# A change to a kernel

A Trainium2 kernel in raw Bass. Each change is traced through the code before it is run; then its result is given, and at the end why.

## The inputs

From the reference program:

~~~python
kernel_name = 'mk_gnn_ffn_d1_gnn_r8_ab3d14'
~~~

The reference program's inputs, by name, type and shape:

~~~text
x: float32 [12500, 256]
src: int32 [212500]
dst: int32 [212500]
L0_gnn_W: float32 [256, 256]
L0_gnn_att_src: float32 [4, 64]
L0_gnn_att_dst: float32 [4, 64]
L0_gnn_bias: float32 [256]
L0_gnn_ln_gamma: float32 [256]
L0_gnn_ln_beta: float32 [256]
L0_ffn_Wr: float32 [256, 8]
L0_ffn_br: float32 [8]
L0_ffn_W1: float32 [8, 256, 512]
L0_ffn_b1: float32 [8, 512]
L0_ffn_W2: float32 [8, 512, 256]
L0_ffn_b2: float32 [8, 256]
L0_ffn_gamma: float32 [256]
L0_ffn_beta: float32 [256]
~~~

## The kernel

This version passes the check below. Parts that the changes do not touch are left out, as marked.

~~~python
from contextlib import ExitStack
import math
import concourse.bass as bass
from concourse import mybir
F32 = mybir.dt.float32
BF16 = mybir.dt.bfloat16
I32 = mybir.dt.int32
U32 = mybir.dt.uint32
ALU = mybir.AluOpType
ACT = mybir.ActivationFunctionType
X = mybir.AxisListType.X
P = 128
TILES = 14
CUTS = (8, 11)
ACT_TILES = 2
CHUNK = TILES * P
ROWS_RING = 4
NEG_SLOPE, LN_EPS, DEN_EPS = 0.2, 1e-5, 1e-16
ROOT_SEED = 1597463007.0
BIG = 1e30
CAPACITY_FACTOR = 1.25
GROUP = 512
def sizes(N, E):
    chunks = -(-E // CHUNK)
    steps = chunks + N // P + 1 + 1
    steps += 1 - steps % 2
    blocks = -(-(N + 3 * P) // P)
    blocks = -(-blocks // ROWS_RING) * ROWS_RING
    groups = -(-N // GROUP)
    return chunks, steps, blocks, groups
class At:
    def __init__(self, k, mul, off):
        self.k, self.mul, self.off = k, mul, off
    def number(self, lead=0):
        return self.k * self.mul + (self.off + lead)
    def slot(self, lead=0):
        return (self.off + lead) % self.mul
    def landed(self, dmas, lead=0):
        return self.k * (16 * dmas) + 16 * dmas * ((self.off + lead) // self.mul + 1)
class Ticks:
    def __init__(self, sem, names, back):
        self.sem, self.names, self.back, self.at = sem, names.split(), back, 0
        assert len(set(self.names)) == len(self.names)
    def mark(self, name, ins):
        assert self.names[self.at % len(self.names)] == name, (name, self.names[self.at % len(self.names)])
        self.at += 1
        ins.then_inc(self.sem, 1)
    def value(self, name, at, lead=0):
        n = len(self.names)
        return at.k * (n * at.mul) + ((at.off + lead + self.back) * n + self.names.index(name) + 1)
    def wait(self, eng, name, at, lead=0):
        eng.wait_ge(self.sem, self.value(name, at, lead))
    def skip(self, eng, names, at):
        i = self.names.index(names[0])
        assert self.names[i:i + len(names)] == list(names) and self.at % len(self.names) == i
        eng.wait_ge(self.sem, self.value(names[0], at) - 1)
        eng.sem_inc(self.sem, len(names))
        self.at += len(names)
    def credit(self, eng, ahead=()):
        full = self.back - bool(ahead)
        self.at = self.names.index(ahead[0]) if ahead else 0
        eng.sem_inc(self.sem, len(self.names) * full + self.at)
    def rest(self, eng, ahead, then=None):
        n, a = self.names.index(then[0]) if then else len(self.names), self.at
        assert self.names[a - len(ahead):a] == list(ahead)
        if a < n:
            eng.wait_ge(self.sem, len(self.names) * (self.back - 1) + a)
            eng.sem_inc(self.sem, n - a)
        self.at = n if then else 0
def build(nc, x, src_t, dst, W, att_src, att_dst, g_bias, g_gamma, g_beta, Wr, br, W1, b1, W2, b2,
          f_gamma, f_beta, out, N, E):
    D = x.shape[1]
    H, C = att_src.shape
    NE, _, F = W1.shape
    KD, KF = D // P, F // P
    chunks, STEPS, BLOCKS, GROUPS = sizes(N, E)
    HC1 = H * (C + 1)
    ONE, AS, AD = HC1, HC1 + 1, HC1 + 1 + H
    TW = AD + H
    R5 = 1 + H
    SR = R5 * TILES
    SHIFT, HAS = HC1, HC1 + H
    AW = HAS + 1
    SCHED = 256
    assert STEPS + 3 <= SCHED and SR <= P and D == H * C
    QB = GROUP // P
    XO_ROWS = (GROUPS + 1) * GROUP
    with ExitStack() as ctx:
        def sb(name, shape, dt=F32):
            return ctx.enter_context(nc.sbuf_tensor(name, shape, dt))
        def sem(name):
            return ctx.enter_context(nc.semaphore(name))
        bank = [ctx.enter_context(nc.psum_tensor(f"bank{i}", [P, 512], F32)) for i in range(8)]
        table = nc.dram_tensor("table", [BLOCKS * P, TW], F32, kind="Internal").ap()
        x_mid = nc.dram_tensor("x_mid", [XO_ROWS, D], F32, kind="Internal").ap()
        sched = nc.dram_tensor("sched", [2, SCHED], I32, kind="Internal").ap()
# ... lines 97 to 112 left out
        y1 = sb("y1", [P, ROWS_RING, 2])
# ... lines 114 to 129 left out
        rows = sb("rows", [P, 2, TILES, TW])
        msg = sb("msg", [P, 2, TILES, HC1])
        oh = sb("oh", [P, 2, TILES, P])
        oh_b = sb("oh_b", [P, 2, TILES, P], BF16)
        ohT = sb("ohT", [P, 2, TILES, P], BF16)
        wcur = sb("wcur", [P, 2, 2])
        node = sb("node", [P, 2])
        sel = sb("sel", [P, 2])
        mask = sb("mask", [P, 2])
        newseg = sb("newseg", [SR, 2, P + 1])
        pen = sb("pen", [SR, 2, P])
        asrc = sb("asrc", [P, SR])
# ... lines 142 to 150 left out
        adsh = sb("adsh", [P, 2, 2 * H])
        adsh_p = sb("adsh_p", [P, 3, 2 * H], BF16)
        adsh_r = sb("adsh_r", [P, 2 * H])
        edge_v = sb("edge_v", [P, TILES, 2 * H])
        ze = sb("ze", [P, TILES, H])
        le = sb("le", [P, TILES, H])
        we = sb("we", [P, 2, TILES, H])
        acc = sb("acc", [P, AW])
        carry = sb("carry", [1, AW])
        r_t = sb("r_t", [1, 1])
        r_m = sb("r_m", [1, 2, H])
        r_d = sb("r_d", [1, 2 * H])
        r_f = sb("r_f", [1, 2 * H])
        r_c = sb("r_c", [1, HC1])
        zs = sb("zs", [P, H])
        ws = sb("ws", [P, H])
        num = sb("num", [P, HC1])
        rden = sb("rden", [P, H])
# ... lines 169 to 171 left out
        ln2 = sb("ln2", [P, 4])
        m_lhs = sb("m_lhs", [P, 2])
        x_o = sb("x_o", [P, 2, D + 1])
# ... lines 175 to 216 left out
        s_setup = sem("s_setup")
        s_once = sem("s_once")
        s_exp = sem("s_exp")
        s_granted = sem("s_granted")
        s_dve_held = sem("s_dve_held")
        s_sp_held = sem("s_sp_held")
        p1_pe = Ticks(sem("p1_pe"), "xT rows", 4)
        p1_dve = Ticks(sem("p1_dve"), "stats mv xT", 4)
        p1_act = Ticks(sem("p1_act"), "ln rstd rows logits", 4)
        MSGS = [f"msg{i}" for i in range((TILES - ACT_TILES) // 2)]
        dve2 = Ticks(sem("dve2"), """
            wcur* r_t newseg* r_sc node* r_mn pen* r_d1 r_d SEL MASK RUNMAX self_z LASTMAX self_l ohT*
            LAST_HI accshift LAST_R LAST_MID mergedshift LAST_LO merged self_d
            NODE_V num0 NOHAS num1 MTILE num2 MNODE num3 AD MAXSELF den ZN rden SHIFT
            biased0 HI biased1 REST MID biased2 LO biased3 st mv EDGE_V gam ZE LE D DMIN
            normed msg0 xmid msg1 st_m msg2 mv_m mu """ + " ".join(MSGS[3:]) + " lhs", 3)
        act2 = Ticks(sem("act2"), "asrc acc rexp carried wself oh_b* carry oh* ln1 y1 we msgs ln2 y2", 3)
        pe2 = Ticks(sem("pe2"), "agg0 lT agg1 lastT agg router nodemax turned* carry expand", 3)
        sp2 = Ticks(sem("sp2"), "stored", 3)
        ROOT = "v vh seed sq0 t0 r0 sq1 t1 r1 sq2 t2 rstd".split()
        DVE3_A = ["st", "mv"] + ROOT + ["xn", "xT"]
        ROOT2 = [n + "'" for n in ROOT]
        HID = [f"h{i}" for i in range(2 * KF)]
# ... lines 240 to 249 left out
        psE = bank[3][:, 0:3 * 2 * H * TILES]
        psA = [bank[i][:, 0:HC1] for i in (4, 5)]
        psC, psZ = bank[6][0:1, 0:AW], bank[7][0:1, 0:D + 1]
# ... lines 253 to 255 left out
        N_ATT = 1 + 4 * KD
        N_WX = N_ATT + KD
        N_LOWS = N_WX + 8
        N_SETUP = N_LOWS + 1 + 2 * 9
        N_WALKED = N_SETUP + 2 + 3
        N_MEAN = N_WALKED + 2
        N_EXP = [N_MEAN + 4, N_MEAN + 13, N_MEAN + 20]
        N_TOP = N_EXP[2] + 3
        N_EXPERT = N_TOP + 5
        WTOP = 9
        block = ctx.enter_context(nc.Block())
        def row(v):
            return v.rearrange("(a d) -> a d", a=1)
        def head_cols(ap):
            return ap.rearrange("p (h c) -> p h c", h=H)
        def over(ap, n):
            return ap.unsqueeze(len(ap.shape)).to_broadcast([*ap.shape, n])
        def hold(eng, counted):
            eng.sem_inc(counted, 1)
        def walk(eng, total, step):
            step(At(0, 2, 0), False)
            with eng.Fori(0, (STEPS - 1) // 2) as k:
                for j in (1, 2):
                    at = At(k, 2, j)
                    with eng.If(at.number() < total):
                        step(at, True)
        def steps_to_run(eng):
            eng.wait_ge(s_sched, 64)
            return eng.value_load(tot_i[0:1, 0:1], min_val=2, max_val=STEPS)
# ... lines 285 to 325 left out
            def load_edges(at, lead):
                slot = at.slot(lead)
                c = sp.value_load(step_tab[0:1, 1, bass.ds(at.number(lead), 1)], min_val=0, max_val=chunks - 1)
                sp.dma_start(idx[slot][:, :], src_t[bass.ds(c * P, P), :]).then_inc(s_idx[slot], 16)
                sp.dma_start(dst_s[:, slot, :], dst.rearrange("(t o e) -> t o e", o=1, e=P)
                             [bass.ds(c * TILES, TILES), :, :].to_broadcast([TILES, R5, P])).then_inc(s_dst[slot], 16)
                sp.dma_start(dst_b[:, slot, :], dst.rearrange("(a e) -> a e", e=CHUNK)
                             [bass.ds(c, 1), :].to_broadcast([P, CHUNK])).then_inc(s_dst[slot], 16)
            def load_window(at, lead):
                slot = at.slot(lead)
                w = sp.value_load(step_tab[0:1, 0, bass.ds(at.number(lead), 1)], min_val=0, max_val=N + P)
                sp.dma_start(tab_w[:, slot, :], table[bass.ds(w, P), :]).then_inc(s_win[slot], 16)
                sp.dma_start(x_w[:, slot, :], x[bass.ds(w, P), :]).then_inc(s_win[slot], 16)
# ... lines 339 to 370 left out
            def load_group(at, lead):
                sp.dma_start(fx[:, at.slot(lead), :, :],
                             x_mid[bass.ds(at.number(lead) * GROUP, GROUP), :].rearrange("(q p) d -> p q d", p=P))\
                  .then_inc(s_fx[at.slot(lead)], 16)
# ... lines 375 to 432 left out
            def gather(at, follows):
                slot = at.slot()
                pool.wait_ge(s_idx[slot], at.landed(1))
                dve2.wait(pool, MSGS[-1], at, -2)
                act2.wait(pool, "msgs", at, -2)
                hold(pool, s_granted)
                for t in range(TILES):
                    pool.indirect_dma_start(rows[:, slot, t, :], None, table,
                                            bass.IndirectOffsetOnAxis(ap=idx[slot][:, t:t + 1], axis=0),
                                            bounds_check=bound, oob_is_err=False).then_inc(s_rows[slot], 16)
            walk(pool, total, gather)
        @block.tensor
        def _(pe):
# ... lines 446 to 450 left out
            def transpose_x(at, lead):
                pe.wait_ge(s_x[at.slot(lead)], at.landed(1, lead))
                p1_dve.wait(pe, "xT", at, lead - 2)
                for k in range(KD):
                    mm = pe.transpose(psX[(at.off + lead) % 2][:, k, :], x_in[:, at.slot(lead), k * P:(k + 1) * P],
                                      ident[:, :])
                p1_pe.mark("xT", mm)
# ... lines 458 to 480 left out
            def turn_one_hots(at, lead):
                dve2.wait(pe, "ohT*", at, lead - 1)
                act2.wait(pe, "oh*", at, lead - 2)
                for t in range(TILES):
                    ps, c = psO[2 * t // TILES], t % (TILES // 2) * P
                    mm = pe.transpose(ps[:, c:c + P], ohT[:, at.slot(lead), t, :], ident_b[:, :])
                pe2.mark("turned*", mm)
            turn_one_hots(At(0, 2, 0), 0)
            pe2.rest(pe, ["turned*"])
            def step(at, follows):
                s, q = at.slot(), at.slot(-1)
                def sums(tiles, name):
                    if not follows:
                        pe2.skip(pe, [name], at)
                        return
                    for t in tiles:
                        if t == 0:
                            act2.wait(pe, "acc", at, -1)
                            act2.wait(pe, "oh*", at, -2)
                        if t == TILES - ACT_TILES:
                            act2.wait(pe, "msgs", at, -1)
                        elif t % 2 == 0 and t // 2 < len(MSGS):
                            dve2.wait(pe, MSGS[t // 2], at, -1)
                        mm = pe.matmul(psA[q], oh[:, q, t, :], msg[:, q, t, :], start=(t == 0), stop=(t == TILES - 1))
                    pe2.mark(name, mm)
                sums(range(0, CUTS[0]), "agg0")
                act2.wait(pe, "asrc", at)
                dve2.wait(pe, "NODE_V", at, -1)
                pe2.mark("lT", pe.matmul(psT, asrc[:, :], ident[:, :], start=True, stop=True))
                sums(range(CUTS[0], CUTS[1]), "agg1")
                dve2.wait(pe, "LASTMAX", at)
                pe2.mark("lastT", pe.matmul(psR, lastmax[:, :], ident[0:SR, 0:SR], start=True, stop=True))
                sums(range(CUTS[1], TILES), "agg")
                if follows:
                    dve2.wait(pe, "lhs", at, -1)
                    pe2.mark("router", pe.matmul(psZ, m_lhs[:, s:s + 1], x_o[:, s, :], start=False, stop=False,
                                                 skip_group_check=True))
                else:
                    pe2.skip(pe, ["router"], at)
                dve2.wait(pe, "LAST_LO", at)
                act2.wait(pe, "oh_b*", at, -1)
                for t in range(TILES):
                    mm = pe.matmul(psM[:, t * 3 * R5:(t + 1) * 3 * R5], oh_b[:, s, t, :],
                                   last_p[:, t, :, :].rearrange("p a r -> p (a r)"), start=True, stop=True)
                pe2.mark("nodemax", mm)
                turn_one_hots(at, 1)
                if follows:
                    dve2.wait(pe, "merged", at)
                    act2.wait(pe, "carry", at, -1)
                    pe2.mark("carry", pe.matmul(psC, sel[:, q:q + 1], acc[:, :], start=True, stop=True))
                else:
                    pe2.skip(pe, ["carry"], at)
                dve2.wait(pe, "LO", at)
                dve2.wait(pe, "EDGE_V", at, -1)
                for t in range(TILES):
                    mm = pe.matmul(psE[:, t * 6 * H:(t + 1) * 6 * H], ohT[:, s, t, :],
# ... lines 537 to 540 left out
            pe.matmul(psZ, num[:, D + 1:D + 2], num[:, 0:D + 1],
                      start=False, stop=False, skip_group_check=True)
            pe.drain().then_inc(s_once, 1)
            pe.wait_ge(s_setup, N_MEAN)
            for k in range(KD):
# ... lines 546 to 552 left out
            pe.wait_ge(s_setup, N_TOP)
            pe.matmul(bank[2][:, 0:2], ones[0:1, :], rt[0:1, WTOP, 0:2], start=True, stop=True).then_inc(s_once, 1)
            pe3.credit(pe, ahead=["xT"])
            def transpose_rows(at, lead):
                dve3.wait(pe, "xn", at, lead - 1)
                dve3.wait(pe, "xT", at, lead - 2)
                for k in range(KD):
                    for q in range(QB):
                        mm = pe.transpose(psF[k][:, q * P:(q + 1) * P],
                                          fxn[:, at.slot(lead), q, k * P:(k + 1) * P], ident[:, :])
                pe3.mark("xT", mm)
# ... lines 564 to 594 left out
        def _(act):
# ... lines 596 to 616 left out
            def copy_one_hots(to, at, lead, name):
                half = TILES // 2
                for i in range(2):
                    ins = act.activation(to[:, at.slot(lead), i * half:(i + 1) * half, :],
                                         psO[i].rearrange("p (t n) -> p t n", n=P), ACT.Copy)
                act2.mark(name, ins)
            def one_hots_b(at, lead):
                pe2.wait(act, "turned*", at, lead - 1)
                copy_one_hots(oh_b, at, lead, "oh_b*")
            def one_hots_f(at, lead):
                pe2.wait(act, "agg", at, lead - 1)
                copy_one_hots(oh, at, lead, "oh*")
# ... lines 629 to 632 left out
            def step(at, follows):
                s, q = at.slot(), at.slot(-1)
                def of_last(name, issue):
                    if follows:
                        act2.mark(name, issue())
                    else:
                        act2.skip(act, [name], at)
                def carried():
                    for h in range(H):
                        ins = act.activation(head_cols(r_c[:, :])[:, h, :], head_cols(carry[:, 0:HC1])[:, h, :],
                                             ACT.Copy, scale=r_f[:, h:h + 1])
                    return ins
                def root(c, var):
                    n = str(c // 2 + 1)
                    of_last("ln" + n, lambda: act.activation(ln2[:, c:c + 1], var, ACT.Ln, bias=eps[:, 0:1]))
                    act2.wait(act, "ln" + n, at)
                    of_last("y" + n, lambda: act.activation(ln2[:, c + 1:c + 2], ln2[:, c:c + 1], ACT.Exp, scale=-0.5))
                act.wait_ge(s_rows[s], at.landed(TILES))
                pe2.wait(act, "lT", at, -1)
                act2.mark("asrc", act.activation(asrc[:, :].rearrange("p (t r) -> p t r", r=R5),
                                                 rows[:, s, :, ONE:AD], ACT.Copy))
                pe2.wait(act, "agg", at)
                dve2.wait(act, "num3", at, -1)
                pe2.wait(act, "carry", at, -1)
                of_last("acc", lambda: act.activation(acc[:, 0:HC1], psA[q], ACT.Copy))
                dve2.wait(act, "r_d", at)
                of_last("rexp", lambda: act.activation(r_f[:, :], r_d[:, :], ACT.Exp))
                act2.wait(act, "rexp", at)
                act2.wait(act, "carry", at, -1)
                of_last("carried", carried)
                dve2.wait(act, "self_d", at)
                of_last("wself", lambda: act.activation(ws[:, :], zs[:, :], ACT.Exp))
                one_hots_b(at, 1)
                pe2.wait(act, "carry", at)
                of_last("carry", lambda: act.activation(carry[:, :], psC, ACT.Copy))
                one_hots_f(at, 1)
                dve2.wait(act, "mv", at)
                root(0, mv2[:, 1:2])
                dve2.wait(act, "DMIN", at)
                act2.mark("we", act.activation(we[:, s, :, :], le[:, :, :], ACT.Exp))
                act2.wait(act, "we", at)
                for t in range(TILES - ACT_TILES, TILES):
                    for h in range(H):
# ... lines 676 to 678 left out
                act2.mark("msgs", ins)
                dve2.wait(act, "mv_m", at)
                root(2, mv2[:, 3:4])
            walk(act, total, step)
            for n in N_EXP:
                act.wait_ge(s_setup, n)
                act.activation(rt[:, 13, :], rt[:, 14, :], ACT.Exp).then_inc(s_exp, 1)
            act3.credit(act)
            def group(at):
                for f in range(2 * KF):
                    e, fk = divmod(f, KF)
                    pe3.wait(act, HID[f], at)
                    if f == 0:
                        pe3.wait(act, "out", at, -1)
                    act3.mark(HID[f], act.activation(hT[:, f, :], psU[f % len(psU)], ACT.Gelu,
                                                     bias=b1_sb[:, e, fk:fk + 1]))
# ... lines 695 to 700 left out
        def _(dve):
            done = [0]
            def link(ins):
                done[0] += 1
                ins.then_inc(s_setup, 1)
                dve.wait_ge(s_setup, done[0])
            link(dve.memset(first[:, :], N))
# ... lines 708 to 764 left out
            def next_wcur(at, lead):
                dve2.mark("wcur*", dve.tensor_copy(wcur[:, at.slot(lead), :], w_tab[:, bass.ds(at.number(lead), 2)]))
            def next_newseg(at, lead):
                s = at.slot(lead)
                dve.wait_ge(s_dst[s], at.landed(2, lead))
                dve2.mark("newseg*", dve.tensor_tensor(newseg[:, s, 1:P], dst_s[:, s, 1:P], dst_s[:, s, 0:P - 1],
                                                       ALU.not_equal))
            def next_node(at, lead):
                s = at.slot(lead)
                dve2.wait(dve, "wcur*", at, lead - 1)
                dve2.mark("node*", dve.tensor_tensor(node[:, s:s + 1], iota_col[:, :], wcur[:, s, 0:1], ALU.add))
            def next_pen(at, lead):
                s = at.slot(lead)
                dve2.wait(dve, "newseg*", at, lead - 1)
                dve2.mark("pen*", dve.tensor_scalar(pen[:, s, :], newseg[:, s, 0:P], -BIG, None, ALU.mult))
            def next_ohT(at, lead):
                s = at.slot(lead)
                pe2.wait(dve, "expand", at, lead - 2)
                dve2.wait(dve, "node*", at, lead - 1)
                dve2.mark("ohT*", dve.tensor_scalar(ohT[:, s, :, :].rearrange("p t n -> p (t n)"), dst_b[:, s, :],
                                                    node[:, s:s + 1], None, ALU.is_equal))
            def step(at, follows):
                s, q = at.slot(), at.slot(-1)
                mark = dve2.mark
                def own(name, lead=0):
                    dve2.wait(dve, name, at, lead)
                def of_last(name, issue):
                    if follows:
                        mark(name, issue())
                    else:
                        dve2.skip(dve, [name], at)
                def head(ap, h):
                    return head_cols(ap)[:, h, :]
                def merge():
                    for h in range(H):
                        ins = dve.scalar_tensor_tensor(out=head(acc[0:1, 0:HC1], h), in0=head(acc[0:1, 0:HC1], h),
                                                       scalar=r_f[:, H + h:H + h + 1], in1=head(r_c[:, :], h),
                                                       op0=ALU.mult, op1=ALU.add)
                    return ins
                def num_of(h):
                    of_last(f"num{h}", lambda: dve.scalar_tensor_tensor(
                        out=head(num[:, :], h), in0=head(tab_w[:, q, 0:HC1], h), scalar=ws[:, h:h + 1],
                        in1=head(acc[:, 0:HC1], h), op0=ALU.mult, op1=ALU.add))
                def biased(h):
                    c = slice(h * C, (h + 1) * C)
                    of_last(f"biased{h}", lambda: dve.scalar_tensor_tensor(
                        out=o[:, c], in0=head(num[:, :], h)[:, 0:C], scalar=rden[:, h:h + 1], in1=g_aff[:, 0, c],
                        op0=ALU.mult, op1=ALU.add))
                def message(name):
                    t = 2 * MSGS.index(name)
                    mark(name, dve.tensor_tensor(
                        msg[:, s, t:t + 2, :].rearrange("p t (h c) -> p t h c", h=H),
                        rows[:, s, t:t + 2, 0:HC1].rearrange("p t (h c) -> p t h c", h=H),
                        over(we[:, s, t:t + 2, :], C + 1), ALU.mult))
                r_sc, r_mn = r_m[:, 0, :], r_m[:, 1, :]
                next_wcur(at, 1)
                act2.wait(dve, "carry", at, -1)
                of_last("r_t", lambda: dve.tensor_scalar(r_t[:, :], carry[:, HAS:HAS + 1], BIG, -BIG, ALU.mult, ALU.add))
                next_newseg(at, 1)
                own("r_t")
                of_last("r_sc", lambda: dve.tensor_scalar(r_sc, carry[:, SHIFT:HAS], r_t[:, 0:1], None, ALU.add))
                next_node(at, 1)
                own("r_sc")
                of_last("r_mn", lambda: dve.tensor_tensor(r_mn, r_sc, adsh[0:1, q, H:], ALU.max))
                next_pen(at, 1)
                own("r_mn")
                of_last("r_d1", lambda: dve.tensor_tensor(r_d[:, 0:H], r_sc, r_mn, ALU.subtract))
                of_last("r_d", lambda: dve.tensor_tensor(r_d[:, H:], adsh[0:1, q, H:], r_mn, ALU.subtract))
                pe2.wait(dve, "carry", at, -1)
                mark("SEL", dve.tensor_tensor(sel[:, s:s + 1], node[:, s:s + 1], wcur[:, s, 1:2], ALU.is_equal))
                mark("MASK", dve.tensor_tensor(mask[:, s:s + 1], node[:, s:s + 1], wcur[:, s, 1:2], ALU.is_lt))
                pe2.wait(dve, "lT", at)
                mark("RUNMAX", dve.tensor_tensor_scan(runmax[:, :], pen[:, s, :], psT, -BIG, ALU.add, ALU.max))
                of_last("self_z", lambda: dve.tensor_tensor(zs[:, :], tab_w[:, q, AS:AD], tab_w[:, q, AD:TW], ALU.add))
                own("RUNMAX")
                mark("LASTMAX", dve.tensor_tensor(lastmax[:, :], runmax[:, :], newseg[:, s, 1:P + 1], ALU.mult))
# ... lines 841 to 844 left out
                pr, part = psR.rearrange("p (t r) -> p t r", r=R5), [last_p[:, :, i, :] for i in range(3)]
                pe2.wait(dve, "lastT", at)
                mark("LAST_HI", dve.tensor_copy(part[0], pr))
                act2.wait(dve, "acc", at)
                of_last("accshift", lambda: dve.tensor_copy(acc[:, SHIFT:HAS], adsh[:, q, H:]))
                own("LAST_HI")
                mark("LAST_R", dve.tensor_tensor(last_r[:, :, :], pr, part[0], ALU.subtract))
                mark("LAST_MID", dve.tensor_tensor(part[1], pr, part[0], ALU.subtract))
                own("accshift")
                of_last("mergedshift", lambda: dve.tensor_copy(acc[0:1, SHIFT:HAS], r_mn))
                own("LAST_MID")
                mark("LAST_LO", dve.tensor_tensor(part[2], last_r[:, :, :], part[1], ALU.subtract))
                act2.wait(dve, "carried", at)
                of_last("merged", merge)
                own("mergedshift")
                of_last("self_d", lambda: dve.tensor_tensor(zs[:, :], zs[:, :], acc[:, SHIFT:HAS], ALU.subtract))
                pe2.wait(dve, "nodemax", at)
                mark("NODE_V", dve.tensor_reduce(node_v[:, :, :], psM.rearrange("p (t a r) -> p t r a", a=3, r=R5),
                                                 X, ALU.add))
                act2.wait(dve, "wself", at)
                own("merged")
                num_of(0)
                own("NODE_V")
                mark("NOHAS", dve.tensor_scalar(nohas[:, :], node_v[:, :, 0], BIG, -BIG, ALU.mult, ALU.add))
                num_of(1)
                own("NOHAS")
                mark("MTILE", dve.tensor_tensor(mtile[:, :, :], node_v[:, :, 1:R5], over(nohas[:, :], H), ALU.add))
                num_of(2)
                own("MTILE")
                mark("MNODE", dve.tensor_reduce(mnode[:, :], mtile[:, :, :].rearrange("p t h -> p h t"), X, ALU.max))
                num_of(3)
                dve.wait_ge(s_win[s], at.landed(2))
                mark("AD", dve.tensor_copy(adsh[:, s, 0:H], tab_w[:, s, AD:TW]))
                own("MNODE")
                mark("MAXSELF", dve.tensor_tensor(mnode[:, :], mnode[:, :], tab_w[:, s, AS:AD], ALU.max))
                own("num3")
                of_last("den", lambda: dve.tensor_scalar(rden[:, :], head_cols(num[:, :])[:, :, C], DEN_EPS, None, ALU.add))
                own("MAXSELF")
                mark("ZN", dve.tensor_tensor(zn[:, :], mnode[:, :], tab_w[:, s, AD:TW], ALU.add))
                own("den")
                of_last("rden", lambda: dve.reciprocal(rden[:, :], rden[:, :]))
                own("ZN")
                mark("SHIFT", dve.scalar_tensor_tensor(out=adsh[:, s, H:], in0=zn[:, :], scalar=NEG_SLOPE, in1=zn[:, :],
                                                       op0=ALU.mult, op1=ALU.max))
                own("rden")
                biased(0)
                part = [adsh_p[:, i, :] for i in range(3)]
                own("SHIFT")
                mark("HI", dve.tensor_copy(part[0], adsh[:, s, :]))
                biased(1)
                own("HI")
                mark("REST", dve.tensor_tensor(adsh_r[:, :], adsh[:, s, :], part[0], ALU.subtract))
                mark("MID", dve.tensor_tensor(part[1], adsh[:, s, :], part[0], ALU.subtract))
                biased(2)
                own("MID")
                mark("LO", dve.tensor_tensor(part[2], adsh_r[:, :], part[1], ALU.subtract))
                biased(3)
                own("biased3")
                of_last("st", lambda: dve.bn_stats(st2[:, :], o[:, :]))
                own("st")
                hold(dve, s_dve_held)
                of_last("mv", lambda: dve.bn_aggr(mv2[:, 0:2], st2[:, :]))
                pe2.wait(dve, "expand", at)
                mark("EDGE_V", dve.tensor_reduce(edge_v[:, :, :], psE.rearrange("p (t a r) -> p t r a", a=3, r=2 * H),
                                                 X, ALU.add))
                own("mv")
                of_last("gam", lambda: dve.scalar_tensor_tensor(out=o[:, :], in0=o[:, :], scalar=mv2[:, 0:1],
                                                                in1=g_aff[:, 1, :], op0=ALU.subtract, op1=ALU.mult))
                own("EDGE_V")
                mark("ZE", dve.tensor_tensor(ze[:, :, :], rows[:, s, :, AS:AD], edge_v[:, :, 0:H], ALU.add))
                own("ZE")
                mark("LE", dve.scalar_tensor_tensor(out=ze[:, :, :], in0=ze[:, :, :], scalar=NEG_SLOPE,
                                                    in1=ze[:, :, :], op0=ALU.mult, op1=ALU.max))
                own("LE")
                act2.wait(dve, "we", at, -1)
                mark("D", dve.tensor_tensor(le[:, :, :], ze[:, :, :], edge_v[:, :, H:], ALU.subtract))
                own("D")
                mark("DMIN", dve.tensor_scalar(le[:, :, :], le[:, :, :], 0.0, None, ALU.min))
                act2.wait(dve, "y1", at)
                own("gam")
                of_last("normed", lambda: dve.scalar_tensor_tensor(out=o[:, :], in0=o[:, :], scalar=ln2[:, 1:2],
                                                                   in1=g_aff[:, 2, :], op0=ALU.mult, op1=ALU.add))
                act2.wait(dve, "we", at)
                pe2.wait(dve, "agg", at, -1)
                message(MSGS[0])
                own("normed")
                sp2.wait(dve, "stored", at, -1)
                pe2.wait(dve, "router", at, -1)
                of_last("xmid", lambda: dve.scalar_tensor_tensor(out=x_o[:, q, 0:D], in0=o[:, :], scalar=0.0,
                                                                 in1=x_w[:, q, :], op0=ALU.max, op1=ALU.add))
                message(MSGS[1])
                own("xmid")
                of_last("st_m", lambda: dve.bn_stats(st2[:, :], x_o[:, q, 0:D]))
                message(MSGS[2])
                own("st_m")
                hold(dve, s_dve_held)
                of_last("mv_m", lambda: dve.bn_aggr(mv2[:, 2:4], st2[:, :]))
                own("mv_m")
                of_last("mu", lambda: dve.tensor_copy(x_o[:, q, D:D + 1], mv2[:, 2:3]))
                for name in MSGS[3:]:
                    message(name)
                act2.wait(dve, "y2", at)
                of_last("lhs", lambda: dve.tensor_tensor(m_lhs[:, q:q + 1], ln2[:, 3:4], mask[:, q:q + 1], ALU.mult))
            start = At(0, 2, 0)
            for stage, name, then in ((next_wcur, "wcur*", "newseg*"), (next_newseg, "newseg*", "node*"),
                                      (next_node, "node*", "pen*"), (next_pen, "pen*", "ohT*"), (next_ohT, "ohT*", None)):
                stage(start, 0)
                dve2.rest(dve, [name], [then] if then else None)
            walk(dve, total, step)
            link(dve.drain())
            odd = total % 2
            link(dve.tensor_copy(num[:, 0:D + 1], x_o[:, bass.ds(odd, 1), :].rearrange("p a d -> p (a d)")))
            link(dve.tensor_copy(num[:, D + 1:D + 2], m_lhs[:, bass.ds(odd, 1)]))
            assert done[0] == N_WALKED
# ... lines 959 to 967 left out
            def softmax(src, to):
                link(dve.tensor_reduce(rt[:, 15, 0:1], rt[:, src, :], X, ALU.max))
                link(dve.tensor_scalar(rt[:, 14, :], rt[:, src, :], rt[:, 15, 0:1], None, ALU.subtract))
                assert done[0] == N_EXP[exps[0]]
                exps[0] += 1
                dve.wait_ge(s_exp, exps[0])
                link(dve.tensor_reduce(rt[:, 15, 1:2], rt[:, 13, :], X, ALU.add))
                link(dve.reciprocal(rt[:, 15, 2:3], rt[:, 15, 1:2]))
                link(dve.tensor_scalar(rt[:, to, :], rt[:, 13, :], rt[:, 15, 2:3], None, ALU.mult))
# ... lines 977 to 1004 left out
            def normalise(at, at3, lead):
                s = at.slot(lead)
                dve.wait_ge(s_fx[at3.slot(lead)], at3.landed(1, lead))
                rstd_of(at, lead - 1, ["st", "mv"] + ROOT, lambda q: fx[:, at3.slot(lead), q, :])
                for q in range(QB):
                    ins = dve.tensor_scalar(fxn[:, s, q, :], fx[:, at3.slot(lead), q, :], fmv[:, q, 0:1],
                                            ft[:, q:q + 1], ALU.subtract, ALU.mult)
                dve3.mark("xn", ins)
                pe3.wait(dve, "xT", at, lead - 1)
                for k in range(KD):
                    ins = dve.tensor_copy(fxT[:, s, k, :], psF[k])
                dve3.mark("xT", ins)
            def rstd_of(at, lead, names, rows_of):
                def own(name):
                    dve3.wait(dve, name, at, lead)
# ... lines 1020 to 1045 left out
                def own(name):
                    dve3.wait(dve, name, at)
# ... lines 1048 to 1074 left out
def kernel(**inputs):
# ... lines 1076 to 1078 left out
    N, E = inputs["x"].shape[0], inputs["src"].shape[0]
# ... lines 1080 to 1082 left out
    rows = _np.zeros(((blocks + ROWS_RING - 1) * P, host["x"].shape[1]), host["x"].dtype)
# ... lines 1084 to 1088 left out
    def tiles(a):
        return _np.ascontiguousarray(a.reshape(chunks, TILES, P).transpose(0, 2, 1)).reshape(chunks * P, TILES)
    arrays = {"x_rows": rows, "src_tiles": tiles(src), "dst": dst}
    arrays.update((k, host[k]) for k in _WEIGHTS)
    nc = _bacc.Bacc("TRN2", target_bir_lowering=False, num_devices=1)
    args = [nc.dram_tensor(f"in_{k}", a.shape, mybir.dt.from_np(a.dtype), kind="ExternalInput").ap()
            for k, a in arrays.items()]
    args.append(nc.dram_tensor("out_0", (N, rows.shape[1]), F32, kind="ExternalOutput").ap())
# ... lines 1097 to 1099 left out
PAD_NODE = 1 << 20
_WEIGHTS = ["L0_gnn_W", "L0_gnn_att_src", "L0_gnn_att_dst", "L0_gnn_bias", "L0_gnn_ln_gamma", "L0_gnn_ln_beta",
# ... lines 1102 to 1104 left out
~~~

## The check

Each version is built for the chip and then run in the instruction-level simulator with its race detector on. The run must end, and the outputs must be finite and agree with the reference within bounds. A version can fail by a data race, a semaphore race, a deadlock, NaN or inf, wrong values, a read of memory that it has not written, or a refusal by the build. The simulator fills memory that was never written with NaN and refuses most reads of bytes that still belong to an earlier tile.

## Change 1, to the kernel above

~~~diff
--- before.py
+++ after.py
@@ -11,7 +11,7 @@
 X = mybir.AxisListType.X
 P = 128
 TILES = 14
-CUTS = (8, 11)
+CUTS = (6, 9, 12)
 ACT_TILES = 2
 CHUNK = TILES * P
 ROWS_RING = 4
@@ -225,13 +225,13 @@
         p1_act = Ticks(sem("p1_act"), "ln rstd rows logits", 4)
         MSGS = [f"msg{i}" for i in range((TILES - ACT_TILES) // 2)]
         dve2 = Ticks(sem("dve2"), """
-            wcur* r_t newseg* r_sc node* r_mn pen* r_d1 r_d SEL MASK RUNMAX self_z LASTMAX self_l ohT*
-            LAST_HI accshift LAST_R LAST_MID mergedshift LAST_LO merged self_d
-            NODE_V num0 NOHAS num1 MTILE num2 MNODE num3 AD MAXSELF den ZN rden SHIFT
-            biased0 HI biased1 REST MID biased2 LO biased3 st mv EDGE_V gam ZE LE D DMIN
-            normed msg0 xmid msg1 st_m msg2 mv_m mu """ + " ".join(MSGS[3:]) + " lhs", 3)
-        act2 = Ticks(sem("act2"), "asrc acc rexp carried wself oh_b* carry oh* ln1 y1 we msgs ln2 y2", 3)
-        pe2 = Ticks(sem("pe2"), "agg0 lT agg1 lastT agg router nodemax turned* carry expand", 3)
+            wcur* r_t newseg* r_sc node* r_mn pen* r_d1 r_d RUNMAX self_z LASTMAX self_l ohT*
+            LAST_HI SEL LAST_R LAST_MID MASK LAST_LO
+            NODE_V accshift NOHAS merged0 MTILE merged1 MNODE merged2 AD MAXSELF merged3 ZN mergedshift SHIFT
+            self_d HI REST MID LO num0 num1 num2 num3 EDGE_V den ZE rden LE biased0 biased1 D biased2 DMIN biased3
+            st msg0 mv msg1 gam msg2 normed msg3 xmid msg4 st_m """ + " ".join(MSGS[5:]) + " mv_m mu", 3)
+        act2 = Ticks(sem("act2"), "asrc acc rexp carried wself oh_b* carry oh* we ln1 y1 msgs ln2 y2 lhs", 3)
+        pe2 = Ticks(sem("pe2"), "agg0 lT agg1 lastT agg2 nodemax agg router turned* carry expand", 3)
         sp2 = Ticks(sem("sp2"), "stored", 3)
         ROOT = "v vh seed sq0 t0 r0 sq1 t1 r1 sq2 t2 rstd".split()
         DVE3_A = ["st", "mv"] + ROOT + ["xn", "xT"]
@@ -510,22 +510,24 @@
                 sums(range(CUTS[0], CUTS[1]), "agg1")
                 dve2.wait(pe, "LASTMAX", at)
                 pe2.mark("lastT", pe.matmul(psR, lastmax[:, :], ident[0:SR, 0:SR], start=True, stop=True))
-                sums(range(CUTS[1], TILES), "agg")
-                if follows:
-                    dve2.wait(pe, "lhs", at, -1)
-                    pe2.mark("router", pe.matmul(psZ, m_lhs[:, s:s + 1], x_o[:, s, :], start=False, stop=False,
-                                                 skip_group_check=True))
-                else:
-                    pe2.skip(pe, ["router"], at)
+                sums(range(CUTS[1], CUTS[2]), "agg2")
                 dve2.wait(pe, "LAST_LO", at)
                 act2.wait(pe, "oh_b*", at, -1)
                 for t in range(TILES):
                     mm = pe.matmul(psM[:, t * 3 * R5:(t + 1) * 3 * R5], oh_b[:, s, t, :],
                                    last_p[:, t, :, :].rearrange("p a r -> p (a r)"), start=True, stop=True)
                 pe2.mark("nodemax", mm)
+                sums(range(CUTS[2], TILES), "agg")
+                if follows:
+                    act2.wait(pe, "lhs", at, -1)
+                    dve2.wait(pe, "mu", at, -1)
+                    pe2.mark("router", pe.matmul(psZ, m_lhs[:, s:s + 1], x_o[:, s, :], start=False, stop=False,
+                                                 skip_group_check=True))
+                else:
+                    pe2.skip(pe, ["router"], at)
                 turn_one_hots(at, 1)
                 if follows:
-                    dve2.wait(pe, "merged", at)
+                    dve2.wait(pe, "mergedshift", at)
                     act2.wait(pe, "carry", at, -1)
                     pe2.mark("carry", pe.matmul(psC, sel[:, q:q + 1], acc[:, :], start=True, stop=True))
                 else:
@@ -666,10 +668,10 @@
                 pe2.wait(act, "carry", at)
                 of_last("carry", lambda: act.activation(carry[:, :], psC, ACT.Copy))
                 one_hots_f(at, 1)
+                dve2.wait(act, "DMIN", at)
+                act2.mark("we", act.activation(we[:, s, :, :], le[:, :, :], ACT.Exp))
                 dve2.wait(act, "mv", at)
                 root(0, mv2[:, 1:2])
-                dve2.wait(act, "DMIN", at)
-                act2.mark("we", act.activation(we[:, s, :, :], le[:, :, :], ACT.Exp))
                 act2.wait(act, "we", at)
                 for t in range(TILES - ACT_TILES, TILES):
                     for h in range(H):
@@ -679,6 +681,9 @@
                 act2.mark("msgs", ins)
                 dve2.wait(act, "mv_m", at)
                 root(2, mv2[:, 3:4])
+                act2.wait(act, "y2", at)
+                pe2.wait(act, "router", at, -1)
+                of_last("lhs", lambda: act.activation(m_lhs[:, q:q + 1], mask[:, q:q + 1], ACT.Copy, scale=ln2[:, 3:4]))
             walk(act, total, step)
             for n in N_EXP:
                 act.wait_ge(s_setup, n)
@@ -795,12 +800,11 @@
                         dve2.skip(dve, [name], at)
                 def head(ap, h):
                     return head_cols(ap)[:, h, :]
-                def merge():
-                    for h in range(H):
-                        ins = dve.scalar_tensor_tensor(out=head(acc[0:1, 0:HC1], h), in0=head(acc[0:1, 0:HC1], h),
-                                                       scalar=r_f[:, H + h:H + h + 1], in1=head(r_c[:, :], h),
-                                                       op0=ALU.mult, op1=ALU.add)
-                    return ins
+                def merge(h):
+                    first_row = head(acc[0:1, 0:HC1], h)
+                    of_last(f"merged{h}", lambda: dve.scalar_tensor_tensor(
+                        out=first_row, in0=first_row, scalar=r_f[:, H + h:H + h + 1], in1=head(r_c[:, :], h),
+                        op0=ALU.mult, op1=ALU.add))
                 def num_of(h):
                     of_last(f"num{h}", lambda: dve.scalar_tensor_tensor(
                         out=head(num[:, :], h), in0=head(tab_w[:, q, 0:HC1], h), scalar=ws[:, h:h + 1],
@@ -830,9 +834,6 @@
                 own("r_mn")
                 of_last("r_d1", lambda: dve.tensor_tensor(r_d[:, 0:H], r_sc, r_mn, ALU.subtract))
                 of_last("r_d", lambda: dve.tensor_tensor(r_d[:, H:], adsh[0:1, q, H:], r_mn, ALU.subtract))
-                pe2.wait(dve, "carry", at, -1)
-                mark("SEL", dve.tensor_tensor(sel[:, s:s + 1], node[:, s:s + 1], wcur[:, s, 1:2], ALU.is_equal))
-                mark("MASK", dve.tensor_tensor(mask[:, s:s + 1], node[:, s:s + 1], wcur[:, s, 1:2], ALU.is_lt))
                 pe2.wait(dve, "lT", at)
                 mark("RUNMAX", dve.tensor_tensor_scan(runmax[:, :], pen[:, s, :], psT, -BIG, ALU.add, ALU.max))
                 of_last("self_z", lambda: dve.tensor_tensor(zs[:, :], tab_w[:, q, AS:AD], tab_w[:, q, AD:TW], ALU.add))
@@ -845,106 +846,111 @@
                 pr, part = psR.rearrange("p (t r) -> p t r", r=R5), [last_p[:, :, i, :] for i in range(3)]
                 pe2.wait(dve, "lastT", at)
                 mark("LAST_HI", dve.tensor_copy(part[0], pr))
-                act2.wait(dve, "acc", at)
-                of_last("accshift", lambda: dve.tensor_copy(acc[:, SHIFT:HAS], adsh[:, q, H:]))
+                pe2.wait(dve, "carry", at, -1)
+                mark("SEL", dve.tensor_tensor(sel[:, s:s + 1], node[:, s:s + 1], wcur[:, s, 1:2], ALU.is_equal))
                 own("LAST_HI")
                 mark("LAST_R", dve.tensor_tensor(last_r[:, :, :], pr, part[0], ALU.subtract))
                 mark("LAST_MID", dve.tensor_tensor(part[1], pr, part[0], ALU.subtract))
-                own("accshift")
-                of_last("mergedshift", lambda: dve.tensor_copy(acc[0:1, SHIFT:HAS], r_mn))
+                act2.wait(dve, "lhs", at, -1)
+                mark("MASK", dve.tensor_tensor(mask[:, s:s + 1], node[:, s:s + 1], wcur[:, s, 1:2], ALU.is_lt))
                 own("LAST_MID")
                 mark("LAST_LO", dve.tensor_tensor(part[2], last_r[:, :, :], part[1], ALU.subtract))
-                act2.wait(dve, "carried", at)
-                of_last("merged", merge)
-                own("mergedshift")
-                of_last("self_d", lambda: dve.tensor_tensor(zs[:, :], zs[:, :], acc[:, SHIFT:HAS], ALU.subtract))
                 pe2.wait(dve, "nodemax", at)
                 mark("NODE_V", dve.tensor_reduce(node_v[:, :, :], psM.rearrange("p (t a r) -> p t r a", a=3, r=R5),
                                                  X, ALU.add))
-                act2.wait(dve, "wself", at)
-                own("merged")
-                num_of(0)
+                act2.wait(dve, "acc", at)
+                of_last("accshift", lambda: dve.tensor_copy(acc[:, SHIFT:HAS], adsh[:, q, H:]))
                 own("NODE_V")
                 mark("NOHAS", dve.tensor_scalar(nohas[:, :], node_v[:, :, 0], BIG, -BIG, ALU.mult, ALU.add))
-                num_of(1)
+                act2.wait(dve, "carried", at)
+                merge(0)
                 own("NOHAS")
                 mark("MTILE", dve.tensor_tensor(mtile[:, :, :], node_v[:, :, 1:R5], over(nohas[:, :], H), ALU.add))
-                num_of(2)
+                merge(1)
                 own("MTILE")
                 mark("MNODE", dve.tensor_reduce(mnode[:, :], mtile[:, :, :].rearrange("p t h -> p h t"), X, ALU.max))
-                num_of(3)
+                merge(2)
                 dve.wait_ge(s_win[s], at.landed(2))
                 mark("AD", dve.tensor_copy(adsh[:, s, 0:H], tab_w[:, s, AD:TW]))
                 own("MNODE")
                 mark("MAXSELF", dve.tensor_tensor(mnode[:, :], mnode[:, :], tab_w[:, s, AS:AD], ALU.max))
-                own("num3")
-                of_last("den", lambda: dve.tensor_scalar(rden[:, :], head_cols(num[:, :])[:, :, C], DEN_EPS, None, ALU.add))
+                merge(3)
                 own("MAXSELF")
                 mark("ZN", dve.tensor_tensor(zn[:, :], mnode[:, :], tab_w[:, s, AD:TW], ALU.add))
-                own("den")
-                of_last("rden", lambda: dve.reciprocal(rden[:, :], rden[:, :]))
+                own("accshift")
+                of_last("mergedshift", lambda: dve.tensor_copy(acc[0:1, SHIFT:HAS], r_mn))
                 own("ZN")
                 mark("SHIFT", dve.scalar_tensor_tensor(out=adsh[:, s, H:], in0=zn[:, :], scalar=NEG_SLOPE, in1=zn[:, :],
                                                        op0=ALU.mult, op1=ALU.max))
-                own("rden")
-                biased(0)
+                own("mergedshift")
+                of_last("self_d", lambda: dve.tensor_tensor(zs[:, :], zs[:, :], acc[:, SHIFT:HAS], ALU.subtract))
                 part = [adsh_p[:, i, :] for i in range(3)]
                 own("SHIFT")
                 mark("HI", dve.tensor_copy(part[0], adsh[:, s, :]))
-                biased(1)
                 own("HI")
                 mark("REST", dve.tensor_tensor(adsh_r[:, :], adsh[:, s, :], part[0], ALU.subtract))
                 mark("MID", dve.tensor_tensor(part[1], adsh[:, s, :], part[0], ALU.subtract))
-                biased(2)
                 own("MID")
                 mark("LO", dve.tensor_tensor(part[2], adsh_r[:, :], part[1], ALU.subtract))
+                act2.wait(dve, "wself", at)
+                own("merged3")
+                for h in range(H):
+                    num_of(h)
+                pe2.wait(dve, "expand", at)
+                mark("EDGE_V", dve.tensor_reduce(edge_v[:, :, :], psE.rearrange("p (t a r) -> p t r a", a=3, r=2 * H),
+                                                 X, ALU.add))
+                own("num3")
+                of_last("den", lambda: dve.tensor_scalar(rden[:, :], head_cols(num[:, :])[:, :, C], DEN_EPS, None, ALU.add))
+                own("EDGE_V")
+                mark("ZE", dve.tensor_tensor(ze[:, :, :], rows[:, s, :, AS:AD], edge_v[:, :, 0:H], ALU.add))
+                own("den")
+                of_last("rden", lambda: dve.reciprocal(rden[:, :], rden[:, :]))
+                own("ZE")
+                mark("LE", dve.scalar_tensor_tensor(out=ze[:, :, :], in0=ze[:, :, :], scalar=NEG_SLOPE,
+                                                    in1=ze[:, :, :], op0=ALU.mult, op1=ALU.max))
+                own("rden")
+                biased(0)
+                biased(1)
+                own("LE")
+                act2.wait(dve, "we", at, -1)
+                mark("D", dve.tensor_tensor(le[:, :, :], ze[:, :, :], edge_v[:, :, H:], ALU.subtract))
+                biased(2)
+                own("D")
+                mark("DMIN", dve.tensor_scalar(le[:, :, :], le[:, :, :], 0.0, None, ALU.min))
                 biased(3)
                 own("biased3")
                 of_last("st", lambda: dve.bn_stats(st2[:, :], o[:, :]))
+                act2.wait(dve, "we", at)
+                pe2.wait(dve, "agg", at, -1)
+                message(MSGS[0])
                 own("st")
                 hold(dve, s_dve_held)
                 of_last("mv", lambda: dve.bn_aggr(mv2[:, 0:2], st2[:, :]))
-                pe2.wait(dve, "expand", at)
-                mark("EDGE_V", dve.tensor_reduce(edge_v[:, :, :], psE.rearrange("p (t a r) -> p t r a", a=3, r=2 * H),
-                                                 X, ALU.add))
+                message(MSGS[1])
                 own("mv")
                 of_last("gam", lambda: dve.scalar_tensor_tensor(out=o[:, :], in0=o[:, :], scalar=mv2[:, 0:1],
                                                                 in1=g_aff[:, 1, :], op0=ALU.subtract, op1=ALU.mult))
-                own("EDGE_V")
-                mark("ZE", dve.tensor_tensor(ze[:, :, :], rows[:, s, :, AS:AD], edge_v[:, :, 0:H], ALU.add))
-                own("ZE")
-                mark("LE", dve.scalar_tensor_tensor(out=ze[:, :, :], in0=ze[:, :, :], scalar=NEG_SLOPE,
-                                                    in1=ze[:, :, :], op0=ALU.mult, op1=ALU.max))
-                own("LE")
-                act2.wait(dve, "we", at, -1)
-                mark("D", dve.tensor_tensor(le[:, :, :], ze[:, :, :], edge_v[:, :, H:], ALU.subtract))
-                own("D")
-                mark("DMIN", dve.tensor_scalar(le[:, :, :], le[:, :, :], 0.0, None, ALU.min))
+                message(MSGS[2])
                 act2.wait(dve, "y1", at)
                 own("gam")
                 of_last("normed", lambda: dve.scalar_tensor_tensor(out=o[:, :], in0=o[:, :], scalar=ln2[:, 1:2],
                                                                    in1=g_aff[:, 2, :], op0=ALU.mult, op1=ALU.add))
-                act2.wait(dve, "we", at)
-                pe2.wait(dve, "agg", at, -1)
-                message(MSGS[0])
+                message(MSGS[3])
                 own("normed")
                 sp2.wait(dve, "stored", at, -1)
                 pe2.wait(dve, "router", at, -1)
                 of_last("xmid", lambda: dve.scalar_tensor_tensor(out=x_o[:, q, 0:D], in0=o[:, :], scalar=0.0,
                                                                  in1=x_w[:, q, :], op0=ALU.max, op1=ALU.add))
-                message(MSGS[1])
+                message(MSGS[4])
                 own("xmid")
                 of_last("st_m", lambda: dve.bn_stats(st2[:, :], x_o[:, q, 0:D]))
-                message(MSGS[2])
+                for name in MSGS[5:]:
+                    message(name)
                 own("st_m")
                 hold(dve, s_dve_held)
                 of_last("mv_m", lambda: dve.bn_aggr(mv2[:, 2:4], st2[:, :]))
                 own("mv_m")
                 of_last("mu", lambda: dve.tensor_copy(x_o[:, q, D:D + 1], mv2[:, 2:3]))
-                for name in MSGS[3:]:
-                    message(name)
-                act2.wait(dve, "y2", at)
-                of_last("lhs", lambda: dve.tensor_tensor(m_lhs[:, q:q + 1], ln2[:, 3:4], mask[:, q:q + 1], ALU.mult))
             start = At(0, 2, 0)
             for stage, name, then in ((next_wcur, "wcur*", "newseg*"), (next_newseg, "newseg*", "node*"),
                                       (next_node, "node*", "pen*"), (next_pen, "pen*", "ohT*"), (next_ohT, "ohT*", None)):
~~~

### Trace

1. The hunks, in order:
   - `CUTS` becomes `(6, 9, 12)`.
   - The tick lists are reordered. `lhs` moves from dve2 to act2, `merged` becomes `merged0..3`, and pe2 gains `agg2`.
   - PE: `agg2` is added, `nodemax` precedes `agg` and `router`, `router` waits on act2 `lhs` and dve2 `mu`, and `carry` waits on `mergedshift`.
   - ACT: `we` precedes `root(0)`. A new ACT write of `m_lhs[:, q]` reads `mask[:, q]` and `ln2[:, 3:4]`.
   - DVE: `merge(h)` is split.
   - DVE: SEL and MASK leave the top of the step, and MASK gains a wait on act2 `lhs` at -1.
   - DVE: acc, num, biased, LayerNorm and message work is rescheduled on `acc`, `num`, `rden`, `o`, `st2`, `mv2`, `msg` and `x_o`. The DVE write of `m_lhs` and its `y2` wait are removed.

2. Do the marks match the lists? There are (14-2)/2 = 6 messages, msg0..msg5. DVE code order after DMIN is biased3, st, msg0, mv, msg1, gam, msg2, normed, msg3, xmid, msg4, st_m, msg5, mv_m, mu, and the list reads the same. Earlier, MNODE, merged2, AD, MAXSELF, merged3, ZN, mergedshift, SHIFT, self_d, HI, REST, MID, LO, num0..3, EDGE_V, den, ZE, rden, LE, biased0, biased1, D, biased2, DMIN agrees. ACT `we ln1 y1 msgs ln2 y2 lhs` and PE `agg2 nodemax agg router turned*` agree too. The lead-in order wcur*, newseg*, node*, pen*, ohT* is unchanged, so `rest` still meets its assertions.

3. Are all 14 tiles summed? The ranges are 0-5, 6-8, 9-11 and 12-13. Tile 6 waits msg3, 8 waits msg4, 10 waits msg5, 12 waits `msgs`. Tile 7 uses msg3, tile 9 msg4 and tile 11 msg5, all already awaited. `start` is set at t=0 only and `stop` at t=13. Between them nodemax writes psM while the sums write bank 4 or 5; psM's bank is in left-out lines. Nothing printed puts it in bank 4 or 5.

4. Can the new waits form a cycle? At step 5, MASK needs ACT lhs of 4, which needs router of 3 and mv_m of 4; both precede. PE nodemax of 5 needs LAST_LO of 5, whose prerequisites include carry of 4. PE agg of 5 follows, ACT acc of 5 needs it, and DVE reaches accshift only after NODE_V, which needs nodemax alone. Carry of 5 needs mergedshift of 5, and DVE reaches that after ACT `carried`, which needs acc and r_d. Near the end, ACT `we` needs DMIN, then DVE msg0 needs `we`, then ACT ln1 needs mv after msg0. No cycle appears. At step 0 `skip` pays every of-last tick, `lhs` on act2 included, once the preceding tick has arrived.

5. Is acc safe? PE carry waits mergedshift, which follows accshift, merged3 and all earlier DVE ticks, so row 0 is merged and SEL of the preceding step has landed. ACT overwrites acc only after num3 and carry of the preceding step. `num_of` waits merged3 and wself; self_d waits mergedshift. accshift waits acc, itself behind PE carry at -1. Those accesses are ordered.

6. Is sel or mask overwritten early? Step 5 writes slot 1. PE carry of 4 read sel slot (4-1)%2 = 1, and SEL waits carry at -1. ACT lhs of 4 read mask slot 1, and MASK waits lhs at -1. Both slots are protected. wcur and node slot s are rewritten only by the following step's lookahead, behind DVE's own waits on later ticks of this step, such as `own("NODE_V")`.

7. Is m_lhs safe inside the walk? ACT lhs of 5 writes slot 0. Router of 4 read slot 0, and ACT waits router at -1. Router of 6 reads slot 0 after `act2.wait(pe, "lhs", at, -1)`. x_o slot 0 also has its own `mu` wait there. The scale operand `ln2[:, 3:4]` is waited by `act2.wait(act, "y2", at)`. The Trainium skill lets an ACTIVATE take a `[128,1]` pointer scale, so the instruction form is legal.

8. Which waits went with the removed blocks? The DVE `act2.wait(dve, "y2", at)` has gone. For ln2 columns 2 and 3, the reader now sits on ACT, and the next step's `act2.wait(act, "rexp", at)` counts past the earlier lhs. The `pe2.wait(dve, "router", at, -1)` still precedes xmid. Message 0 still waits agg at -1. LayerNorm reads wait st, mv, y1, st_m and mv_m in turn.

9. What reads m_lhs after the walk? The unchanged tail is `walk(dve, total, step)`, `link(dve.drain())`, a copy of x_o, then `link(dve.tensor_copy(num[:, D + 1:D + 2], m_lhs[:, bass.ds(odd, 1)]))`. Take total = 10. The last step is 9, with q = 8 % 2 = 0, and `odd` = 10 % 2 = 0. Take total = 11: the last step is 10, q = 1, odd = 1. So DVE reads exactly the column that the last lhs writes. Router inside the walk never consumes it; this tail exists for that purpose.

10. What orders that read behind ACT's write? Formerly lhs was DVE's own instruction, and the drain covered it. Now ACT, after mv_m of the last step, issues ln2, y2 and lhs. DVE issues mu, drain, the x_o copy and the m_lhs copy. `dve.drain()` concerns DVE alone. `link` waits only `s_setup`, incremented by DVE's own instructions at this point: `N_WALKED = N_SETUP + 2 + 3` ends with the three printed links. The last act2 wait DVE performs is y1 of the last step, before normed, whose value is below ln2, y2 and lhs. The PE waits of that step concern earlier lhs values. The walk's `Fori` and `If` are per engine, and no printed line joins them. Since the engines synchronise only through semaphores, as the Trainium skill states, the write and read of `m_lhs[:, q]` are unordered.

11. Could some other printed wait close it? PE's closing matmul reads num, not m_lhs, and comes later. ACT's `act.wait_ge(s_setup, n)` for the first softmax orders later ACT work after DVE, which is the wrong direction. Nothing closes the read. With an Exp and two further short activations ahead of the value, DVE may well take the column from two steps earlier, so wrong router means could follow as well.

12. Weighing: list order, sums, cycles and in-loop slots hold. The uncovered pair is ACT lhs of the final step against DVE's tail copy. It is present for every total and needs no unlucky schedule to be unordered. A stale value would surface only later, at the output comparison, so the forecast is a data race.

Verdict before the run: it fails with a data race (chance of passing: 4 in 100).

### Result

The version failed with a data race.

~~~text
RaceCondition: Single-core race (core 0)
READ(m_lhs) without proper synchronization with prior op WRITE(m_lhs) which is Activation instruction #3647, but this READ is only synchronized with Activation instructions through #3636.
Prior Instruction I-2059 : ACT Activation wait:S[pe2]>=R[Activation_tmp_2056] out=[dt.float32@m_lhs_set:[[2, 128], [1, 1]]] in=[dt.float32@mask_set:[[2, 128], [1, 1]], 0, dt.float32@ln2_set+3:[[4, 128], [1, 1]], 0] func=ActivationFunctionType.Copy  update:S[act2]++1
Current Instruction I-3162 : DVE TensorCopy out=[dt.float32@num_set+257:[[260, 128], [1, 1]]] in=[dt.float32@m_lhs_set:R[DVE_tmp_3165][[2, 128], [1, 1]]]  update:S[s_setup]++1
~~~

## Trying a fix

Steps 9 to 12 found this fault. The prior write, Activation #3647 on `m_lhs`, is the final `lhs`; the DVE TensorCopy into `num_set+257` is the tail copy, synchronised only through #3636. A repair can make DVE wait for that final `lhs` tick before the copy.

~~~diff
--- before.py
+++ after.py
@@ -961,4 +961,5 @@
             odd = total % 2
             link(dve.tensor_copy(num[:, 0:D + 1], x_o[:, bass.ds(odd, 1), :].rearrange("p a d -> p (a d)")))
+            act2.wait(dve, "lhs", At(total, 1, -1))
             link(dve.tensor_copy(num[:, D + 1:D + 2], m_lhs[:, bass.ds(odd, 1)]))
             assert done[0] == N_WALKED
~~~

`At(total, 1, -1)` names step `total - 1`. With 15 act2 names and `back` of 3, the wait is for `15 * total + 45`, exactly the count after the last `lhs`. ACT needs only `mv_m` and the earlier router for it, so no cycle arises, and the `s_setup` count is unchanged. The risks are `total` as a register in `wait_ge` and a later fault that the first one hid; in-loop waits already use such expressions, so a pass is likely. Chance of passing: 91 in 100.

The patched version passed the check.

The pass confirms that `total` works in `wait_ge` and the check found no later fault behind the first; the patched version was not run on a chip. The patch cures the fault: the `x_o` copy stays ahead of the wait, and the walk's overlap and the whole change are kept. "ACT needs only `mv_m` and the earlier router" is too narrow: `act2.wait(act, "y2", at)` also precedes `lhs`, on ACT's own tick, so no cycle arises.

## Why change 1 failed

The deciding rule, from the Trainium skill and borne out by the run, is that engines are ordered only by semaphores. Before the change DVE wrote `m_lhs` itself, so `link(dve.drain())` protected the tail's read. A chip would be exposed too: DVE can read the value of two steps earlier. Not run.

The trace in hindsight. The forecast was right. Steps 9 and 10 decided it, and both hold: the tail reads the column just written, and DVE's own drain with a last act2 wait on `y1` does not cover ACT's write. The recount of messages (6), tile ranges (6, 3, 3, 2) and slots agrees. The patched version's pass supports steps 2 to 8 as far as the simulator sees. Step 3 rested partly on the left-out bank of `psM`. The wrong means in step 11 were a possibility and stay not run.

To carry over. When the write of a buffer moves to another engine, list every reader, the code after the loop included, and check that a drain or own-engine wait which used to cover the write is replaced by a semaphore wait that follows from the new writer's completion, directly or through another engine.
